# Decayed key-value scan mixing, then a Hadamard-based normalised gated feed-forward layer

A Trainium2 kernel in raw Bass, and a series of changes to it. Each change is traced through the code, then its result is given.

The eight batches are worked in four groups of two; 32 product slots (four groups times `JT` = 8) carry the feed-forward part, and each compute engine runs a list of extra stages between those slots. The tensor engine makes the key transposes, the `fwht` and `ones` sums, the `m` weight transforms and the gate, up and down products. The scalar engine takes exponentials, logarithms, SiLU and the rounded high parts; the vector and Pool engines do scans, Newton steps and most of the low parts. The PSUM banks `UG`, `OD`, `KZ`, `FX` and `VB` are reused for different results, and every hand-over between engines rests on a semaphore count such as `a_ready`, `m_lo` or `f_scaled`.

## The inputs

The reference program's inputs, by name, type and shape:

~~~text
x: float32 [8, 128, 256]
ctx_2048: float32 [8, 128, 256]
g_xattn: float32 [1]
g_ffn: float32 [1]
L0_xattn_w: float32 [256]
L0_xattn_u: float32 [256]
L0_ffn_SU_ug: float32 [256]
L0_ffn_SU_dp: float32 [1024]
L0_ffn_Wscale_ug: float32 [2048]
L0_ffn_Wscale_dp: float32 [256]
L0_ffn_W_up: float32 [1024, 256]
L0_ffn_W_gate: float32 [1024, 256]
L0_ffn_W_down: float32 [256, 1024]
~~~

## The kernel

This version passes the check below. Parts that the changes do not touch are left out, as marked.

~~~python
from contextlib import ExitStack
import concourse.bass as bass
from concourse import mybir
F32 = mybir.dt.float32
F32R = mybir.dt.float32r
ALU = mybir.AluOpType
ACT = mybir.ActivationFunctionType
P = 128
NB = 8
C = 256
INTER = 1024
CT = C // P
JT = INTER // P
GB = 2
NG = NB // GB
GT = GB * P
GROUPS = ((0,), (1,), (2,), (3,))
LAST = len(GROUPS) - 1
SLOTS = len(GROUPS) * JT
EPS = 1e-5
C_MAX, C_MIN = 56.0, -50.0
M_NEG, M_POS = 0.45, 0.05
SCALE_DP = INTER ** -0.5
V_W, V_U, V_SUG, V_SDP, V_SUP, V_SGATE, V_WDP, V_GATE = 0, 2, 4, 6, 14, 22, 30, 32
NV = 34
WARM = GT
NBANKS = 4
LAG = 6
TAIL = 3
WHOLE = (0, 1)
HELD = (0, 1)
RING = 4
NM = JT // 2
PE_STAGES = {
    -1: [("warm", 9), ("keys", 0), ("warm", 5), ("center", 0), ("w", 0), ("warm", 2), ("x_part", 0), ("w_rest", 0), ("w", 1), ("w", 2),
        ("w_rest", 1), ("w", 3), ("y_part", 0), ("keys", 1), ("w_rest", 2), ("ones", 0), ("w_rest", 3), ("warm_kz", 9)],
    0: [("keys", 2)],
    1: [("m", 0)],
    2: [("m", 1)],
    3: [("fwht", 1), ("m", 2)],
    4: [("keys", 3), ("m", 3), ("ones", 1)],
    9: [("fwht", 2)],
    12: [("ones", 2)],
    16: [("fwht", 3)],
    18: [("ones", 3)],
}
ACT_STAGES = {
    -1: [("setup", 0), ("own", 0), ("decay", 0), ("keys", 0), ("ratio", 0), ("signs", 0), ("center", 0), ("recip", 0), ("w_hi", 0), ("w_lo", 0), ("w_hi", 1),
        ("w_hi", 2), ("w_lo", 1), ("w_hi", 3), ("w_hi", 4), ("ve1", 2), ("square", 0), ("ve1", 3), ("keys", 1), ("rstd2", 0), ("norm1", 2), ("f_hi", 0),
        ("w_lo", 2), ("recip", 1), ("w_lo", 3), ("w_hi", 5), ("keys", 2)],
    1: [("m_hi", 0), ("w_hi", 6)],
    2: [("m_hi", 1), ("w_hi", 7)],
    3: [("square", 1), ("m_hi", 2)],
    4: [("exp_block", (("recip", 2), ("m_hi", 3), ("rstd2", 1), ("keys", 3))), ("f_hi", 1)],
    6: [("x_hi", 2)],
    9: [("square", 2)],
    12: [("exp_block", (("rstd2", 2), ("recip", 3))), ("f_hi", 2)],
    14: [("x_hi", 3)],
    16: [("square", 3)],
    18: [("exp_block", (("rstd2", 3),)), ("f_hi", 3)],
}
DVE_STAGES = {
    -1: [("stats1", 0), ("setup_rows", 0), ("norm1", 0), ("setup_shift", 0), ("stats1", 1), ("outs", 0), ("scan_a", 0), ("mix_den", 0),
        ("av", 0), ("scan_av", 0), ("mix_num", 0), ("estimate", 0), ("newton", 0), ("stats1", 2), ("stats1", 3),
        ("scan_a", 1), ("root", 0), ("f_scaled", 0), ("mix_den", 1), ("f_lo", 0), ("av", 1), ("scan_av", 1), ("mix_num", 1),
        ("estimate", 1), ("newton", 1), ("x1", 1)],
    0: [("scan_a", 2), ("mix_den", 2)],
    1: [("m_lo", 0)],
    2: [("m_lo", 1)],
    3: [("scan_av", 2), ("m_lo", 2), ("mix_num", 2)],
    4: [("m_lo", 3), ("root", 1), ("f_scaled", 1), ("f_lo", 1), ("estimate", 2), ("newton", 2)],
    5: [("x1", 2)],
    6: [("scan_a", 3), ("x_lo", 2)],
    8: [("mix_den", 3), ("scan_av", 3)],
    9: [("mix_num", 3)],
    12: [("root", 2), ("f_scaled", 2), ("f_lo", 2), ("estimate", 3)],
    13: [("newton", 3), ("x1", 3)],
    14: [("x_lo", 3)],
    18: [("root", 3), ("f_scaled", 3), ("f_lo", 3)],
}
POOL_STAGES = {
    -1: [("rstd1", 0), ("rstd1", 1), ("fly", 0), ("fly", 1), ("error", 0), ("norm1", 1), ("fly", 2), ("rstd1", 2), ("fly", 3), ("rstd1", 3),
        ("fly", 4), ("fly", 6), ("fly", 5), ("fly", 7), ("w_lo", 4), ("error", 1), ("w_lo", 5), ("av", 2), ("norm1", 3)],
    1: [("w_lo", 6)],
    2: [("w_lo", 7)],
    3: [("error", 2)],
    5: [("av", 3)],
    6: [("x1_first", 0)],
    9: [("sum", 2)],
    11: [("error", 3)],
    16: [("sum", 3)],
}
def stages(table):
    return [part for q in range(-1, SLOTS) for item in table.get(q, []) for part in (item[1] if item[0] == "exp_block" else (item,))]
def places(table, name):
    return [g for n, g in stages(table) if n == name]
def group(q):
    return q // JT
def width(q):
    return GT * len(GROUPS[group(q)])
FILLS = []
# ... lines 102 to 105 left out
INDEX = {item: n for n, item in enumerate(FILLS)}
HALVES = [item for item in FILLS if item[0] in ("gate", "up")]
FILLED = {item: n + 1 for n, item in enumerate(HALVES)}
W_HI, M_HI = (places(ACT_STAGES, n) for n in ("w_hi", "m_hi"))
W_FULL, W_REST = (places(PE_STAGES, n) for n in ("w", "w_rest"))
X_HI = places(ACT_STAGES, "x_hi")
M_FULL = places(PE_STAGES, "m")
SHARED = ("norm1", "av", "error", "w_lo", "m_lo", "fly", "x_lo")
ON_DVE = {n: places(DVE_STAGES, n) for n in SHARED}
ON_POOL = {n: places(POOL_STAGES, n) for n in SHARED}
ON_ACT = {n: places(ACT_STAGES, n) for n in SHARED}
def build(nc, x, xt, ct, rows, consts, weights, w_down, out):
    with ExitStack() as stack:
        def sb(name, shape, dt=F32):
            return stack.enter_context(nc.sbuf_tensor(name, shape, dt))
        def bank(name):
            return stack.enter_context(nc.psum_tensor(name, [P, 512], F32))
        def sem(name):
            return stack.enter_context(nc.semaphore(name))
        X = sb("X", [P, NB, C])
        XT = sb("XT", [P, NG, CT, GT])
        V = sb("V", [P, NG, CT, GB, P])
        VR = sb("VR", [1, C])
        HI = sb("HI", [P, 3 * P + NV])
        STEP = sb("STEP", [P, GT])
        STEPR = sb("STEPR", [P, GT], F32R)
        WPLUS = sb("WPLUS", [P, C], F32R)
        TG = sb("TG", [P, 2])
        DEC, SUMU, CUR, RATIO, MPOS, NEGM, OUTS = (sb(n, [P, CT]) for n in ("DEC", "SUMU", "CUR", "RATIO", "MPOS", "NEGM", "OUTS"))
        NHALF = sb("NHALF", [P, GB])
        EPSC = sb("EPSC", [P, 1])
        ONES = sb("ONES", [P, P])
        MEAN, OWN = (sb(n, [P, P], F32R) for n in ("MEAN", "OWN"))
        GG = sb("GG", [P, CT, CT, P], F32R)
        AT = sb("AT", [P, CT, CT, P], F32R)
        D0 = sb("D0", [P, CT, GB, P])
        ALPHA = sb("ALPHA", [P, JT])
        WN = sb("WN", [P, 2, JT, C])
        WTH = sb("WTH", [P, 2, JT, CT, P], F32R)
        WTL = sb("WTL", [P, 2, JT, CT, P], F32R)
        DN = sb("DN", [P, JT, C])
        NI = sb("NI", [P, P], F32R)
        DB = sb("DB", [P, JT, C])
        MH = sb("MH", [P, JT, C], F32R)
        ML = sb("ML", [P, JT, C], F32R)
# ... lines 151 to 153 left out
        EA = sb("EA", [P, NG - len(HELD), CT, GB, P])
        SQ = sb("SQ", [P, CT * GT + 1])
        SP_ = sb("SP_", [P, CT * GT + 1])
        YT = sb("YT", [P, CT, GT])
        DEN, R0 = (sb(n, [P, 2, CT, GB, P]) for n in ("DEN", "R0"))
        XH = sb("XH", [P, CT, GT], F32R)
        XL = sb("XL", [P, CT, GT], F32R)
        FSQ = sb("FSQ", [P, CT, GT])
        FSUM = sb("FSUM", [P, GT])
        RR, RB = (sb(n, [P, GT]) for n in ("RR", "RB"))
        FN = sb("FN", [P, CT, GT])
        FH = sb("FH", [P, NG, CT, GT], F32R)
        FL = sb("FL", [P, NG, CT, GT], F32R)
        S = sb("S", [P, RING * GT])
        H = sb("H", [P, RING * GT])
        HH = sb("HH", [P, JT, 2 * GT], F32R)
        HL = sb("HL", [P, JT, 2 * GT], F32R)
        UG = [bank(f"UG{i}") for i in range(NBANKS)]
        OD = bank("OD")
        KZ = bank("KZ")
        FX = bank("FX")
        VB = bank("VB")
        HAD, NEG, IDENT, VT = HI[:, 0:P], HI[:, P:2 * P], HI[:, 2 * P:3 * P], HI[:, 3 * P:3 * P + NV]
# ... lines 177 to 199 left out
        def arrival(g):
            return min(g, 2)
        def total(g, t):
            if g == LAST:
                return (FX, VB)[t][:, 0:GT * len(GROUPS[g])]
            return (OD, KZ)[g % 2][:, t * GT:(t + 1) * GT]
        def fill(item):
            if item[0] == "m":
                return (KZ, VB, OD, OD)[M_FULL.index(item[1])]
            return UG[INDEX[item] % NBANKS]
        def ring(tile, q):
            n, places = width(q), RING * GT // width(q)
            return tile[:, q % places * n:(q % places + 1) * n]
        def before(q):
            return q - RING
        def gate_part(q):
            return fill(("up", q))[:, 0:GT] if width(q) == GT else fill(("gate", q))[:, :]
        def up_part(q):
            return fill(("up", q))[:, GT:2 * GT] if width(q) == GT else fill(("up", q))[:, :]
        def wait_bank_free(eng, item):
            if item[0] == "m":
                k = M_FULL.index(item[1])
                if k == 0:
                    eng.wait_ge(a_ready, 3)
                elif k == 1:
                    eng.wait_ge(e_ready, 3)
                elif k == 2:
                    eng.wait_ge(x1_ready, 1)
                else:
                    wait_shared(eng, "m_lo", M_FULL[2])
                return
            n = INDEX[item] - NBANKS
# ... lines 232 to 239 left out
        def wait_shared(eng, name, *items):
            for on, done in ((ON_DVE, by_dve), (ON_POOL, by_pool), (ON_ACT, by_act)):
                counts = [on[name].index(n) + 1 for n in items if n in on[name]]
                if counts:
                    eng.wait_ge(done[name], max(counts))
        def w_part(tile, n):
            m, j = n % 2, 2 * (n // 2)
            return tile[:, m, j:j + 2, :, :].rearrange("p j t q -> p (j t q)")
        def n_part(n):
            return WN[:, n % 2, 2 * (n // 2):2 * (n // 2) + 2, :].rearrange("p j c -> p (j c)")
        def m_part(tile, a):
            return tile[:, 2 * a:2 * a + 2, :].rearrange("p j c -> p (j c)")
        def exps(g):
            if g in HELD:
                return OD[:, :].rearrange("p (t b q) -> p t b q", t=CT, b=GB)
            return EA[:, g - len(HELD), :, :, :]
        def values(g):
            if g in HELD:
                return OD[:, :].rearrange("p (t b q) -> p t b q", t=CT, b=GB)
            return V[:, g, :, :, :]
        def states(tile):
            return tile[:, 0:CT * GT].rearrange("p (t b q) -> p t b q", t=CT, b=GB)
        def lanes(tile):
            return tile.rearrange("p t b q -> p (t b) q")
        def normalise(eng, g, done):
            eng.wait_ge(rstd1, g + 1)
            for b in range(GB):
                n = GB * g + b
                i = eng.tensor_scalar(X[:, n, :], X[:, n, :], MV1[:, n, 0:1], RS1[:, n:n + 1], ALU.subtract, ALU.mult)
            i.then_inc(done, 1)
        def multiply_values(eng, g, done):
            eng.wait_ge(ctx_in[arrival(g)], 16)
            if g in HELD:
                eng.wait_ge(den_ready, g + 1)
            else:
                eng.wait_ge(a_ready, g + 1)
            eng.tensor_tensor(lanes(values(g)), lanes(exps(g)), lanes(V[:, g, :, :, :]), ALU.mult).then_inc(done, 1)
        def reciprocal_error(eng, g, done):
            eng.wait_ge(r0_ready, g + 1)
            eng.tensor_tensor(lanes(DEN[:, g % 2, :, :, :]), lanes(DEN[:, g % 2, :, :, :]), lanes(R0[:, g % 2, :, :, :]), ALU.mult).then_inc(done, 1)
        def split_weight(eng, n, done):
            eng.wait_ge(w_hi, W_HI.index(n) + 1)
            src = fill(("w", n))[:, :] if n in W_FULL else n_part(n)
            eng.tensor_tensor(w_part(WTL, n), src, w_part(WTH, n).bitcast(F32), ALU.subtract).then_inc(done, 1)
        def split_x1(eng, g, done):
            eng.wait_ge(x_hi, X_HI.index(g) + 1)
            if X_HI.index(g):
                eng.wait_ge(f_full, g)
            eng.tensor_tensor(XL[:, :, :], XT[:, g, :, :], XH[:, :, :].bitcast(F32), ALU.subtract).then_inc(done, 1)
        def fly(eng, n, done):
            level, h, sign = n // 4, n // 2 % 2, n % 2
            half = slice(h * JT // 2, (h + 1) * JT // 2)
            if level:
                wait_shared(eng, "fly", 2 * h, 2 * h + 1)
                s, d = (a[:, half, :].rearrange("p (two r) c -> p two (r c)", two=2) for a in (DB, DN))
                eng.tensor_tensor(d[:, sign, :], s[:, 0, :], s[:, 1, :], ALU.subtract if sign else ALU.add).then_inc(done, 1)
            else:
                eng.wait_ge(down_in, 16)
                s, d = (a[:, half, :].rearrange("p (i two) c -> p i two c", two=2) for a in (DN, DB))
                eng.tensor_tensor(d[:, :, sign, :], s[:, :, 0, :], s[:, :, 1, :], ALU.subtract if sign else ALU.add).then_inc(done, 1)
        block = stack.enter_context(nc.Block())
        @block.sync
        def _(sp):
            def load_x(i):
                b = slice(GB * i, GB * (i + 1) if i < 2 else NB)
                sp.dma_start(X[:, b, :], x[:, b, :]).then_inc(x_in[i], 16)
            def load_xt(i):
                g = slice(i, i + 1 if i < 2 else NG)
                sp.dma_start(XT[:, g, :, :], xt[:, g, :, :]).then_inc(xt_in[i], 16)
            def load_ctx(i):
                g = slice(i, i + 1 if i < 2 else NG)
                sp.dma_start(V[:, g, :, :, :], ct[:, g, :, :, :]).then_inc(ctx_in[i], 16)
            def load_w(m, h):
                j = slice(h * JT // 2, (h + 1) * JT // 2)
                sp.dma_start(WN[:, m, j, :], weights[:, m, j, :]).then_inc(w_in[m, h], 16)
            load_x(0)
            sp.dma_start(VR[:, :], rows).then_inc(row_in, 16)
            sp.dma_start(HI[:, :], consts).then_inc(const_in, 16)
            load_x(1)
            load_ctx(0)
            sp.dma_start(DN[:, :, :], w_down).then_inc(down_in, 16)
            load_w(0, 0)
            load_xt(0)
            load_w(1, 0)
            load_x(2)
            load_w(0, 1)
            load_w(1, 1)
            load_ctx(1)
            load_xt(1)
            load_ctx(2)
            load_xt(2)
            for g in range(LAST):
                sp.wait_ge(out_ready, CT * (g + 1))
                sp.dma_start(out[:, g, :, :], XT[:, g, :, :]).then_inc(stored, 16)
            for t in range(CT):
                sp.wait_ge(out_ready, CT * LAST + t + 1)
                sp.dma_start(out[:, GROUPS[LAST][0]:NG, t, :], XT[:, GROUPS[LAST][0]:NG, t, :]).then_inc(stored, 16)
            sp.wait_ge(stored, 16 * (LAST + CT))
        @block.gpsimd
        def _(pool):
            pool.memset(ONES[:, :], 1.0 / C).then_inc(ones_set, 1)
            pool.memset(WPLUS[:, :].bitcast(F32), 0.0).then_inc(plus_clear, 1)
            pool.iota(STEP[:, :].rearrange("p (b q) -> p b q", b=GB), [[0, GB], [-1, P]], 0, 0, allow_small_or_imprecise_dtypes=True).then_inc(steps_set, 1)
            pool.wait_ge(steps_set, 1)
            pool.tensor_copy(STEPR[:, :], STEP[:, :]).then_inc(steps_r, 1)
            pool.memset(D0[:, :, :, :], 0.0).then_inc(d_clear, 1)
            pool.memset(NHALF[:, :], -0.5).then_inc(half, 1)
            pool.memset(MEAN[:, :].bitcast(F32), -1.0 / C).then_inc(ones_set, 1)
            pool.memset(SQ[:, 0:1], 0.0).then_inc(pads, 1)
            pool.memset(SP_[:, 0:1], 0.0).then_inc(pads, 1)
            pool.memset(EPSC[:, :], EPS * C).then_inc(eps_set, 1)
            def stage(name, g):
                if name == "rstd1":
                    pool.wait_ge(half, 1)
                    pool.wait_ge(ve1, g + 1)
                    pool.tensor_tensor(RS1[:, GB * g:GB * (g + 1)], VE1[:, GB * g:GB * (g + 1)], NHALF[:, :], ALU.pow).then_inc(rstd1, 1)
                elif name == "fly":
                    fly(pool, g, by_pool["fly"])
                elif name == "x1_first":
                    pool.wait_ge(f_full, 1)
                    pool.tensor_tensor(XT[:, 0, :, :], XT[:, 0, :, :], YT[:, :, :], ALU.add).then_inc(x1_first, 1)
                elif name == "norm1":
                    normalise(pool, g, by_pool["norm1"])
                elif name == "w_lo":
                    split_weight(pool, g, by_pool["w_lo"])
                elif name == "av":
                    multiply_values(pool, g, by_pool["av"])
                elif name == "error":
                    reciprocal_error(pool, g, by_pool["error"])
                elif name == "x_lo":
                    split_x1(pool, g, by_pool["x_lo"])
                elif name == "sum":
                    pool.wait_ge(squared, CT + g)
                    if g > 2:
                        pool.wait_ge(v_full, g)
                    pool.tensor_tensor(FSUM[:, :], FSQ[:, 0, :], FSQ[:, 1, :], ALU.add).then_inc(summed, 1)
            for q in range(-1, SLOTS):
                if q >= 0:
                    n = width(q)
                    pool.wait_ge(h_hi, q + 1)
                    pool.tensor_tensor(HL[:, q % JT, 0:n], ring(H, q), HH[:, q % JT, 0:n].bitcast(F32), ALU.subtract).then_inc(h_lo, 1)
                for name, g in POOL_STAGES.get(q, []):
                    stage(name, g)
        @block.scalar
        def _(act):
            def stage(name, g):
# ... lines 386 to 418 left out
                elif name == "norm1":
# ... lines 420 to 423 left out
                    for b in range(GB):
                        n = GB * g + b
                        act.wait_ge(shifted, GB * ON_ACT["norm1"].index(g) + b + 1)
                        i = act.activation(X[:, n, :], X[:, n, :], ACT.Identity, scale=RS1[:, n:n + 1], bias=NMR[:, n:n + 1])
                    i.then_inc(by_act["norm1"], 1)
                elif name == "keys":
                    act.wait_ge(k_turned, g + 1)
# ... lines 431 to 434 left out
                    for t in range(CT):
                        i = act.activation(exps(g)[:, t, :, :], KZ[:, t * GT:(t + 1) * GT].rearrange("p (b q) -> p b q", b=GB),
                                           ACT.Exp, bias=NEGM[:, t:t + 1])
                    i.then_inc(a_ready, 1)
                elif name == "recip":
                    act.wait_ge(den_ready, g + 1)
                    if g > 1:
                        act.wait_ge(y0_ready, g - 1)
                        wait_shared(act, "error", g - 2)
                    act.activation(R0[:, g % 2, :, :, :], DEN[:, g % 2, :, :, :], ACT.Ln).then_inc(ln_ready, 1)
                    act.wait_ge(ln_ready, g + 1)
# ... lines 446 to 451 left out
                elif name == "w_hi":
                    if g in W_FULL:
                        act.wait_ge(w_full, W_FULL.index(g) + 1)
                        src = fill(("w", g))[:, :]
                    else:
                        act.wait_ge(w_in[g % 2, 1], 16)
                        src = n_part(g)
                    act.activation(w_part(WTH, g), src, ACT.Copy).then_inc(w_hi, 1)
                elif name == "w_lo":
                    act.wait_ge(w_left, W_REST.index(g) + 1)
                    act.activation(w_part(WTL, g), fill(("w", g))[:, :], ACT.Copy).then_inc(by_act["w_lo"], 1)
                elif name == "m_hi":
                    act.wait_ge(m_full, M_FULL.index(g) + 1)
                    act.activation(m_part(MH, g), fill(("m", g))[:, :], ACT.Copy).then_inc(m_hi, 1)
                elif name == "x_hi":
                    act.wait_ge(x1_ready, g)
                    if X_HI.index(g):
                        act.wait_ge(f_full, g)
                    act.activation(XH[:, :, :], XT[:, g, :, :], ACT.Copy).then_inc(x_hi, 1)
                elif name == "square":
                    act.wait_ge(f_full, g + 1)
# ... lines 473 to 482 left out
                elif name == "rstd2":
                    act.wait_ge(v_full, g + 1)
                    if g == 0:
                        act.wait_ge(eps_set, 1)
                    act.activation(RR[:, :], VB[:, 0:GT], ACT.Ln, bias=EPSC[:, 0:1]).then_inc(log_ready, 1)
                    act.wait_ge(log_ready, g + 1)
                    if g:
                        act.wait_ge(e_ready, 3 * g)
                    act.activation(RR[:, :], RR[:, :], ACT.Exp, scale=-0.5).then_inc(rr_ready, 1)
                elif name == "f_hi":
                    for t in range(CT):
                        act.wait_ge(f_scaled, CT * g + t + 1)
                        act.activation(FH[:, g, t, :], FN[:, t, :], ACT.Copy).then_inc(f_hi, 1)
            def hi(q):
                n = width(q)
                act.wait_ge(h_ready, q + 1)
                act.activation(HH[:, q % JT, 0:n], ring(H, q), ACT.Copy).then_inc(h_hi, 1)
            def gate(q):
                j = q % JT
                if q == 0:
                    act.preload_act_table_set("silu_and_others")
                if before(q) >= 0:
                    act.wait_ge(h_ready, before(q) + 1)
                act.wait_ge(filled, FILLED["up" if width(q) == GT else "gate", q])
                act.activation(ring(S, q), gate_part(q), ACT.Silu, scale=VT[:, V_SGATE + j:V_SGATE + j + 1]).then_inc(silu_ready, 1)
                if q:
                    hi(q - 1)
# ... lines 510 to 516 left out
        def _(dve):
            def setup_rows():
                dve.wait_ge(row_in, 16)
                dve.wait_ge(plus_clear, 1)
                dve.tensor_scalar(WPLUS[0:1, :], VR[:, :], 0.0, None, ALU.max).then_inc(wplus, 1)
                dve.wait_ge(wplus, 1)
                dve.scalar_tensor_tensor(out=WPLUS[32:33, :], in0=VR[:, :], scalar=0.0, in1=WPLUS[0:1, :].bitcast(F32),
                                         op0=ALU.max, op1=ALU.subtract).then_inc(wplus, 1)
                dve.wait_ge(const_in, 16)
                dve.tensor_scalar(DEC[:, :], VT[:, V_W:V_W + CT], 0.0, None, ALU.min).then_inc(decay_low, 1)
            def setup_shift():
                dve.wait_ge(const_in, 16)
                dve.scalar_tensor_tensor(out=SUMU[:, :], in0=VT[:, V_W:V_W + CT], scalar=0.0, in1=VT[:, V_U:V_U + CT],
                                         op0=ALU.max, op1=ALU.add).then_inc(c_ready, 1)
                dve.wait_ge(c_ready, 1)
                dve.tensor_scalar(CUR[:, :], SUMU[:, :], C_MAX, C_MIN, ALU.min, ALU.max).then_inc(c_ready, 1)
                dve.wait_ge(c_ready, 2)
                dve.tensor_scalar(MPOS[:, :], CUR[:, :], 0.0, -M_POS, ALU.max, ALU.mult).then_inc(m_ready, 1)
                dve.wait_ge(m_ready, 1)
                dve.scalar_tensor_tensor(out=NEGM[:, :], in0=CUR[:, :], scalar=-M_NEG, in1=MPOS[:, :], op0=ALU.mult, op1=ALU.add).then_inc(m_ready, 1)
            def scan(tile, g, steps, done):
                dve.tensor_tensor_scan(tile[:, 1:CT * GT + 1], D0[:, :, :, :].rearrange("p t b q -> p (t b q)"), steps,
                                       0.0, ALU.mult, ALU.add).then_inc(done, 1)
                dve.wait_ge(done, 2 * g + 1)
                dve.memset(tile[:, P:CT * GT:P], 0.0).then_inc(done, 1)
            def stage(name, g):
                if name == "setup_rows":
# ... lines 544 to 569 left out
                elif name == "scan_a":
                    dve.wait_ge(decay_set, CT)
                    dve.wait_ge(pads, 2)
                    if g:
                        dve.wait_ge(den_ready, g)
                    dve.wait_ge(a_ready, g + 1)
                    scan(SQ, g, OD[:, :] if g in HELD else EA[:, g - len(HELD), :, :, :].rearrange("p t b q -> p (t b q)"), scanned_a)
                elif name == "scan_av":
                    if g:
                        dve.wait_ge(num_ready, g)
                    wait_shared(dve, "av", g)
                    scan(SP_, g, OD[:, :] if g in HELD else V[:, g, :, :, :].rearrange("p t b q -> p (t b q)"), scanned_v)
                elif name == "mix_den":
# ... lines 583 to 609 left out
                elif name == "newton":
                    wait_shared(dve, "error", g)
                    dve.wait_ge(y0_ready, g + 1)
                    y = lanes(values(g)) if g else YT[:, :, :].rearrange("p t (b q) -> p (t b) q", q=P)
                    dve.scalar_tensor_tensor(out=y, in0=lanes(DEN[:, g % 2, :, :, :]), scalar=2.0, in1=lanes(values(g)),
                                             op0=ALU.subtract, op1=ALU.mult).then_inc(y_ready, 1)
                elif name == "x1":
                    dve.wait_ge(y_ready, g + 1)
                    dve.wait_ge(tanh_gate, 1)
                    dve.wait_ge(xt_in[arrival(g)], 16)
                    xg = XT[:, g, :, :].rearrange("p t (b q) -> p (t b) q", q=P)
                    dve.scalar_tensor_tensor(out=xg, in0=lanes(values(g)), scalar=TG[:, 0:1], in1=xg, op0=ALU.mult, op1=ALU.add).then_inc(x1_ready, 1)
                elif name == "x_lo":
                    split_x1(dve, g, by_dve["x_lo"])
                elif name == "root":
                    var = VB[:, 0:GT]
                    dve.wait_ge(rr_ready, g + 1)
                    dve.scalar_tensor_tensor(out=var, in0=var, scalar=EPS * C, in1=RR[:, :], op0=ALU.add, op1=ALU.mult).then_inc(e_ready, 1)
                    dve.wait_ge(e_ready, 3 * g + 1)
                    dve.tensor_tensor(var, var, RR[:, :], ALU.mult).then_inc(e_ready, 1)
                    dve.wait_ge(e_ready, 3 * g + 2)
                    dve.scalar_tensor_tensor(out=RB[:, :], in0=var, scalar=3.0, in1=RR[:, :], op0=ALU.subtract, op1=ALU.mult).then_inc(e_ready, 1)
                elif name == "f_scaled":
                    dve.wait_ge(e_ready, 3 * g + 3)
                    if g:
                        dve.wait_ge(f_hi, CT * g)
                        dve.wait_ge(f_lo, g)
                    for t in range(CT):
                        dve.scalar_tensor_tensor(out=FN[:, t, :], in0=FX[:, t * GT:(t + 1) * GT], scalar=-0.5, in1=RB[:, :],
                                                 op0=ALU.mult, op1=ALU.mult).then_inc(f_scaled, 1)
                elif name == "f_lo":
                    dve.wait_ge(f_hi, CT * (g + 1))
                    dve.tensor_tensor(FL[:, g, :, :], FN[:, :, :], FH[:, g, :, :].bitcast(F32), ALU.subtract).then_inc(f_lo, 1)
                elif name == "fly":
                    fly(dve, g, by_dve["fly"])
                elif name == "w_lo":
                    split_weight(dve, g, by_dve["w_lo"])
                elif name == "m_lo":
                    dve.wait_ge(m_hi, M_HI.index(g) + 1)
                    dve.tensor_tensor(m_part(ML, g), fill(("m", g))[:, :], m_part(MH, g).bitcast(F32), ALU.subtract).then_inc(by_dve["m_lo"], 1)
            def out_of(g, t):
                xg = XT[:, GROUPS[g][0]:GROUPS[g][-1] + 1, t, :]
                dve.wait_ge(down_full, g + 1 if g < LAST else LAST + 1 + t)
                if g == 0:
                    dve.wait_ge(x1_first, 1)
                dve.scalar_tensor_tensor(out=xg, in0=total(g, t).rearrange("p (g n) -> p g n", n=GT), scalar=OUTS[:, t:t + 1], in1=xg,
                                         op0=ALU.mult, op1=ALU.add).then_inc(out_ready, 1)
            def hidden(q):
                j, n = q % JT, width(q)
                dve.wait_ge(silu_ready, q + 1)
                if n > GT:
                    dve.wait_ge(filled, FILLED["up", q])
                if q == 0:
                    dve.wait_ge(alpha, 1)
                    dve.wait_ge(outs, 1)
                if before(q) >= 0:
                    dve.wait_ge(h_lo, before(q) + 1)
                dve.scalar_tensor_tensor(out=ring(H, q), in0=ring(S, q), scalar=ALPHA[:, j:j + 1], in1=up_part(q),
                                         op0=ALU.mult, op1=ALU.mult).then_inc(h_ready, 1)
# ... lines 669 to 675 left out
                    stage(name, g)
            for t in range(CT):
                out_of(LAST, t)
        @block.tensor
        def _(pe):
            def stage(name, g):
                if name in ("warm", "warm_kz"):
                    pe.wait_ge(ones_set, 1)
                    if name == "warm_kz":
                        pe.wait_ge(a_ready, len(HELD))
                    for _ in range(g):
                        pe.matmul((VB if name == "warm" else KZ)[:, 0:WARM].rearrange("p (k q) -> p k q", q=P), ONES[:, :], ONES[:, :].unsqueeze(1).broadcast_to([P, WARM // P, P]),
                                  start=True, stop=True)
                elif name == "keys":
                    if g == 0:
                        pe.wait_ge(const_in, 16)
                    else:
                        pe.wait_ge(a_ready, g)
                    if g == 3:
                        wait_shared(pe, "m_lo", M_FULL[0])
                    wait_shared(pe, "norm1", g)
                    for t in range(CT):
                        for b in range(GB):
                            pe.matmul(KZ[:, t * GT + b * P:t * GT + (b + 1) * P], X[:, GB * g + b, t * P:(t + 1) * P], IDENT, is_transpose=True,
                                      start=(t == 0 and b == 0), stop=False, skip_group_check=True)
                    if g == 0:
# ... lines 702 to 724 left out
                                          start=(name == "x_part" and o == t == 0), stop=(name == "y_part" and t == CT - 1), skip_group_check=True)
                    if name == "y_part":
                        i.then_inc(f_full, 1)
                elif name == "m":
                    item = ("m", g)
                    wait_bank_free(pe, item)
                    wait_shared(pe, "fly", *(4 + 2 * i + g % 2 for i in range(2)))
                    pe.wait_ge(const_in, 16)
                    for i in range(2):
                        had = NEG if i and g // 2 else HAD
                        n = 4 * i + 2 * (g % 2)
                        a = pe.matmul(fill(item)[:, :], had, DN[:, n:n + 2, :].rearrange("p j c -> p (j c)"), start=(i == 0), stop=(i == 1), skip_group_check=True)
                    a.then_inc(m_full, 1)
                elif name == "w":
                    item, m, j = ("w", g), g % 2, 2 * (g // 2)
                    wait_bank_free(pe, item)
                    pe.wait_ge(const_in, 16)
                    pe.wait_ge(w_in[m, j // NM], 16)
# ... lines 743 to 745 left out
                    i.then_inc(w_full, 1)
                elif name == "w_rest":
                    pe.wait_ge(w_hi, W_HI.index(g) + 1)
                    pe.wait_ge(ni_ready, 1)
                    pe.matmul(fill(("w", g))[:, :], NI[:, :], w_part(WTH, g), start=False, stop=True, skip_group_check=True).then_inc(w_left, 1)
                elif name == "fwht":
                    pe.wait_ge(f_scaled, CT * g)
                    if g in WHOLE:
                        pe.wait_ge(x1_ready, g)
                        for t in range(CT):
                            for o in range(CT):
                                i = pe.matmul(FX[:, o * GT:(o + 1) * GT], AT[:, o, t, :].bitcast(F32), XT[:, g, t, :],
                                              start=(o == t == 0), stop=(t == CT - 1), skip_group_check=True)
                    else:
                        pe.wait_ge(x_hi, X_HI.index(g) + 1)
                        for n, part in enumerate((XH, XL)):
                            if n:
                                wait_shared(pe, "x_lo", g)
                            for o in range(CT):
                                for t in range(CT):
                                    i = pe.matmul(FX[:, o * GT:(o + 1) * GT], AT[:, o, t, :], part[:, t, :],
                                                  start=(n == o == t == 0), stop=(n == 1 and t == CT - 1), skip_group_check=True)
                    i.then_inc(f_full, 1)
                elif name == "ones":
                    if g == 1:
                        pe.wait_ge(squared, CT + 1)
                        wait_shared(pe, "m_lo", M_FULL[1])
                        for t in range(CT):
                            i = pe.matmul(VB[:, 0:GT], ONES[:, :], FSQ[:, t, :], start=(t == 0), stop=(t == CT - 1))
                    elif g:
                        pe.wait_ge(e_ready, 3 * g)
                        pe.wait_ge(summed, g - 1)
                        i = pe.matmul(VB[:, 0:GT], ONES[:, :], FSUM[:, :], start=True, stop=True)
# ... lines 779 to 784 left out
            def up(q):
# ... lines 786 to 793 left out
                if fresh:
                    pe.wait_ge(w_hi, max(W_HI.index(j), W_HI.index(j + 1)) + 1)
                def product(m, w, f, t, start, stop):
                    dst = gate_part(q) if m == 0 else up_part(q)
                    return pe.matmul(dst.rearrange("p (g n) -> p g n", n=GT), w[:, m, j, t, :], f[:, chunks, t, :],
                                     start=start, stop=stop, skip_group_check=True)
                if n == GT:
                    for t in range(CT):
                        if j == 0:
                            pe.wait_ge(f_hi, CT * GROUPS[g][-1] + t + 1)
                        for m in range(2):
                            product(m, WTH, FH, t, t == m == 0, False)
                    if fresh:
                        wait_shared(pe, "w_lo", j, j + 1)
                    for m in range(2):
                        for t in range(CT):
                            product(m, WTL, FH, t, False, False)
                    if j == 0:
                        pe.wait_ge(f_lo, GROUPS[g][-1] + 1)
                    for m in range(2):
                        for t in range(CT):
                            a = product(m, WTH, FL, t, False, t == CT - 1)
                    a.then_inc(filled, 1)
                else:
                    for m in range(2):
                        if m:
                            wait_bank_free(pe, ("up", q))
                        if j == 0 and m == 0:
                            pe.wait_ge(f_hi, CT * (GROUPS[g][-1] + 1))
                        for w, f in ((WTH, FH), (WTL, FH), (WTH, FL)):
                            if j == 0 and m == 0 and f is FL:
                                pe.wait_ge(f_lo, GROUPS[g][-1] + 1)
                            for t in range(CT):
                                a = product(m, w, f, t, w is WTH and f is FH and t == 0, f is FL and t == CT - 1)
                        a.then_inc(filled, 1)
            def down_part(q, t):
                g, j = divmod(q, JT)
                n = width(q)
                for k, (m, h) in enumerate(((MH, HH), (ML, HH), (MH, HL))):
                    a = pe.matmul(total(g, t), m[:, j, t * P:(t + 1) * P], h[:, j, 0:n],
                                  start=(j == 0 and k == 0 and (t == 0 or g == LAST)), stop=(j == JT - 1 and k == 2), skip_group_check=True)
                if j == JT - 1 and (t == CT - 1 or g == LAST):
                    a.then_inc(down_full, 1)
            def down(q):
                g, j = divmod(q, JT)
                pe.wait_ge(h_lo, q + 1)
                if q < JT and j % 2 == 0:
                    wait_shared(pe, "m_lo", j // 2)
                for t in range(CT):
                    if j == 0 and (t == 0 or g == LAST):
                        user = g - 2
                        if g == LAST:
                            if t == 0:
                                pe.wait_ge(f_scaled, CT * NG)
                            else:
                                pe.wait_ge(e_ready, 3 * NG)
                        elif user >= 0:
                            pe.wait_ge(out_ready, CT * (user + 1))
                        elif user == -1:
                            pe.wait_ge(a_ready, NG)
                        else:
                            wait_shared(pe, "m_lo", *M_FULL[2:])
                    down_part(q, t)
            for q in range(-1, SLOTS):
# ... lines 858 to 866 left out
            for q in range(SLOTS - LAG, SLOTS - LAG + TAIL):
                down_part(q, 1)
            pe.wait_ge(h_lo, SLOTS)
            down_part(SLOTS - 1, 0)
            for q in range(SLOTS - LAG + TAIL, SLOTS):
                down_part(q, 1)
def hadamard(n):
    import numpy as np
    h = np.ones((1, 1), np.float32)
    while h.shape[0] < n:
        h = np.block([[h, h], [h, -h]])
    return h
def kernel(**inputs):
# ... lines 880 to 882 left out
    def turned(a):
        return np.ascontiguousarray(np.asarray(a).reshape(NG, GB, P, CT, P).transpose(4, 0, 3, 1, 2).reshape(P, NG, CT, GT))
# ... lines 885 to 901 left out
    args = [nc.dram_tensor(n, a.shape, F32, kind="ExternalInput").ap() for n, a in arrays.items()]
    out = nc.dram_tensor("out_0", (P, NG, CT, GT), F32, kind="ExternalOutput").ap()
# ... lines 904 to 907 left out
~~~

## The check

Each version is built for the chip and then run in the instruction-level simulator with its race detector on. The run must end, and the outputs must be finite and agree with the reference within bounds. A version can fail by a data race (a PSUM bank conflict among them), a semaphore race, a deadlock, NaN or inf, wrong values, a read of memory that it has not written, or a refusal by the build. The simulator fills memory that was never written with NaN and refuses most reads of bytes that still belong to an earlier tile.

## Change 1, to the kernel above

~~~diff
--- before.py
+++ after.py
@@ -25,7 +25,7 @@
 NV = 34
 WARM = GT
 NBANKS = 4
-LAG = 6
+LAG = 7
 TAIL = 3
 WHOLE = (0, 1)
 HELD = (0, 1)
@@ -35,10 +35,10 @@
     -1: [("warm", 9), ("keys", 0), ("warm", 5), ("center", 0), ("w", 0), ("warm", 2), ("x_part", 0), ("w_rest", 0), ("w", 1), ("w", 2),
         ("w_rest", 1), ("w", 3), ("y_part", 0), ("keys", 1), ("w_rest", 2), ("ones", 0), ("w_rest", 3), ("warm_kz", 9)],
     0: [("keys", 2)],
-    1: [("m", 0)],
-    2: [("m", 1)],
-    3: [("fwht", 1), ("m", 2)],
-    4: [("keys", 3), ("m", 3), ("ones", 1)],
+    2: [("m", 0)],
+    3: [("fwht", 1), ("m", 1)],
+    4: [("keys", 3), ("ones", 1), ("m", 2)],
+    5: [("m", 3)],
     9: [("fwht", 2)],
     12: [("ones", 2)],
     16: [("fwht", 3)],
@@ -48,10 +48,11 @@
     -1: [("setup", 0), ("own", 0), ("decay", 0), ("keys", 0), ("ratio", 0), ("signs", 0), ("center", 0), ("recip", 0), ("w_hi", 0), ("w_lo", 0), ("w_hi", 1),
         ("w_hi", 2), ("w_lo", 1), ("w_hi", 3), ("w_hi", 4), ("ve1", 2), ("square", 0), ("ve1", 3), ("keys", 1), ("rstd2", 0), ("norm1", 2), ("f_hi", 0),
         ("w_lo", 2), ("recip", 1), ("w_lo", 3), ("w_hi", 5), ("keys", 2)],
-    1: [("m_hi", 0), ("w_hi", 6)],
-    2: [("m_hi", 1), ("w_hi", 7)],
-    3: [("square", 1), ("m_hi", 2)],
-    4: [("exp_block", (("recip", 2), ("m_hi", 3), ("rstd2", 1), ("keys", 3))), ("f_hi", 1)],
+    1: [("w_hi", 6)],
+    2: [("m_hi", 0), ("w_hi", 7)],
+    3: [("square", 1), ("m_hi", 1)],
+    4: [("exp_block", (("recip", 2), ("rstd2", 1), ("m_hi", 2), ("keys", 3))), ("f_hi", 1)],
+    5: [("m_hi", 3)],
     6: [("x_hi", 2)],
     9: [("square", 2)],
     12: [("exp_block", (("rstd2", 2), ("recip", 3))), ("f_hi", 2)],
@@ -65,11 +66,10 @@
         ("scan_a", 1), ("root", 0), ("f_scaled", 0), ("mix_den", 1), ("f_lo", 0), ("av", 1), ("scan_av", 1), ("mix_num", 1),
         ("estimate", 1), ("newton", 1), ("x1", 1)],
     0: [("scan_a", 2), ("mix_den", 2)],
-    1: [("m_lo", 0)],
-    2: [("m_lo", 1)],
-    3: [("scan_av", 2), ("m_lo", 2), ("mix_num", 2)],
-    4: [("m_lo", 3), ("root", 1), ("f_scaled", 1), ("f_lo", 1), ("estimate", 2), ("newton", 2)],
-    5: [("x1", 2)],
+    2: [("m_lo", 0)],
+    3: [("scan_av", 2), ("m_lo", 1), ("mix_num", 2)],
+    4: [("root", 1), ("m_lo", 2), ("f_scaled", 1), ("f_lo", 1), ("estimate", 2), ("newton", 2)],
+    5: [("x1", 2), ("m_lo", 3)],
     6: [("scan_a", 3), ("x_lo", 2)],
     8: [("mix_den", 3), ("scan_av", 3)],
     9: [("mix_num", 3)],
@@ -80,9 +80,9 @@
 }
 POOL_STAGES = {
     -1: [("rstd1", 0), ("rstd1", 1), ("fly", 0), ("fly", 1), ("error", 0), ("norm1", 1), ("fly", 2), ("rstd1", 2), ("fly", 3), ("rstd1", 3),
-        ("fly", 4), ("fly", 6), ("fly", 5), ("fly", 7), ("w_lo", 4), ("error", 1), ("w_lo", 5), ("av", 2), ("norm1", 3)],
-    1: [("w_lo", 6)],
-    2: [("w_lo", 7)],
+        ("fly", 4), ("fly", 6), ("fly", 5), ("fly", 7), ("w_lo", 4), ("error", 1), ("fly", 8), ("w_lo", 5), ("fly", 9), ("av", 2), ("norm1", 3)],
+    1: [("fly", 10), ("w_lo", 6)],
+    2: [("fly", 11), ("w_lo", 7)],
     3: [("error", 2)],
     5: [("av", 3)],
     6: [("x1_first", 0)],
@@ -287,6 +287,11 @@
                 eng.wait_ge(f_full, g)
             eng.tensor_tensor(XL[:, :, :], XT[:, g, :, :], XH[:, :, :].bitcast(F32), ALU.subtract).then_inc(done, 1)
         def fly(eng, n, done):
+            if n >= 8:
+                wait_shared(eng, "fly", 4, 5, 6, 7)
+                s = [DN[:, 4 * i + 2 * (n % 2):4 * i + 2 * (n % 2) + 2, :].rearrange("p j c -> p (j c)") for i in range(2)]
+                eng.tensor_tensor(m_part(DB, n - 8), *s, ALU.subtract if n >= 10 else ALU.add).then_inc(done, 1)
+                return
             level, h, sign = n // 4, n // 2 % 2, n % 2
             half = slice(h * JT // 2, (h + 1) * JT // 2)
             if level:
@@ -769,7 +774,7 @@
                 elif name == "ones":
                     if g == 1:
                         pe.wait_ge(squared, CT + 1)
-                        wait_shared(pe, "m_lo", M_FULL[1])
+                        wait_shared(pe, "m_lo", *M_FULL[1::2])
                         for t in range(CT):
                             i = pe.matmul(VB[:, 0:GT], ONES[:, :], FSQ[:, t, :], start=(t == 0), stop=(t == CT - 1))
                     elif g:
~~~

The change raises `LAG` to 7, moves the `m` stages later, adds `fly` 8 to 11 writing `DB`, and widens the `m_lo` wait in `ones` 1. Two things are to be checked: whether each slot of `HH` and `HL` is rewritten only after the `down_part` calls reading it, and whether every `m_lo` count awaited by `ones` 1 can arrive before the tensor queue passes that wait.

`HH` and `HL` have `JT`, 8, slots indexed `q % JT`, so the first slot to be written a second time is that of q = 8. `LAG = 7` is below 8, and the tail loops up to `SLOTS` cover products 25 to 31, seven different slots. The stop traced next falls in slot 4, before any slot is reused.

`M_FULL` is [0, 1, 2, 3], so `*M_FULL[1::2]` is 1 and 3, and `wait_shared` makes `ones` 1 wait for `m_lo` at 4. Tensor slot 4 lists `("keys", 3), ("ones", 1), ("m", 2)`, and `m` 3 is in slot 5. Ahead of `ones` 1 stand only `m` 0 and `m` 1, so `m_full`, `m_hi` and `m_lo` end at 2. The fourth `m_lo` needs `m_hi` 4, which needs `m_full` 4, which `m` 3 gives from behind `ones` 1.

The vector queue halts sooner still: `root` 1, ahead of `m_lo` 2, waits `rr_ready` 2. `rstd2` 1 on the scalar queue waits `v_full` 2 and reads the `VB` that `ones` 1 fills. Tensor waits for vector, vector for scalar, scalar for tensor.

Verdict: it deadlocks.

Result: the version deadlocked.

~~~text
DeadlockException: Deadlock detected!
simulate(): machine quiescent with 20 timeline(s) still parked — deadlock:
  Core 0: PE waits for DVE, DVE waits for ACT, ACT waits for PE.
  Core 0: PE is stuck at I-1107 (Matmult, kernel.py:779): m_lo_dve (Sem149) is 2 and must be >= 4. DVE I-710 (TensorTensor, kernel.py:654) would add 1, but comes 3 instructions after I-704, where DVE is stuck; 1 more instruction would add to it.
  Core 0: DVE i
~~~

## Change 2, to the kernel above

~~~diff
--- before.py
+++ after.py
@@ -679,12 +679,10 @@
         @block.tensor
         def _(pe):
             def stage(name, g):
-                if name in ("warm", "warm_kz"):
+                if name == "warm":
                     pe.wait_ge(ones_set, 1)
-                    if name == "warm_kz":
-                        pe.wait_ge(a_ready, len(HELD))
                     for _ in range(g):
-                        pe.matmul((VB if name == "warm" else KZ)[:, 0:WARM].rearrange("p (k q) -> p k q", q=P), ONES[:, :], ONES[:, :].unsqueeze(1).broadcast_to([P, WARM // P, P]),
+                        pe.matmul(VB[:, 0:WARM].rearrange("p (k q) -> p k q", q=P), ONES[:, :], ONES[:, :].unsqueeze(1).broadcast_to([P, WARM // P, P]),
                                   start=True, stop=True)
                 elif name == "keys":
                     if g == 0:
@@ -749,7 +747,7 @@
                     pe.wait_ge(ni_ready, 1)
                     pe.matmul(fill(("w", g))[:, :], NI[:, :], w_part(WTH, g), start=False, stop=True, skip_group_check=True).then_inc(w_left, 1)
                 elif name == "fwht":
-                    pe.wait_ge(f_scaled, CT * g)
+                    pe.wait_ge(f_lo, g)
                     if g in WHOLE:
                         pe.wait_ge(x1_ready, g)
                         for t in range(CT):
@@ -844,7 +842,7 @@
                         user = g - 2
                         if g == LAST:
                             if t == 0:
-                                pe.wait_ge(f_scaled, CT * NG)
+                                pe.wait_ge(f_lo, NG)
                             else:
                                 pe.wait_ge(e_ready, 3 * NG)
                         elif user >= 0:
~~~

The change drops the `warm_kz` branch from the tensor engine's `stage`, and makes `fwht` and the last group's first `down` write wait on `f_lo` instead of `f_scaled`. Two things are to be checked: whether `KZ` stays correctly ordered with `warm_kz` still listed in `PE_STAGES`, and whether each awaited `f_lo` count is reached without depending on work queued behind that wait.

`("warm_kz", 9)` now meets `if name == "warm":` and matches none of the printed branches, so it issues no matmul on `KZ`. The next writer in the lists is `keys` 2 in slot 0, which has its own `pe.wait_ge(a_ready, g)` at 2: the exponentials of `keys` 0 and 1 have read the bank. `m` 0 waits `a_ready` 3, and `keys` 3 waits `a_ready` 3 and `m_lo` 0. Each writer carries its own wait, so `KZ` stays ordered.

`f_lo` g waits `f_hi` at `CT * (g + 1)`, and `f_hi` waits `f_scaled` up to the same count. A count of `f_lo` therefore includes the older `f_scaled` count, and `FX` has been read. `fwht` 1 in slot 3 needs one `f_lo`, from the vector list for -1. `fwht` 2 in slot 9 needs two; the second comes in slot 4, fed by `ones` 1 in slot 4. `fwht` 3 in slot 16 needs three, fed by `ones` 2 in slot 12. The last group's first `down` write, product 24, needs `f_lo` 4, fed by `ones` 3 in slot 18. Every source is queued ahead of the wait it serves.

Verdict: it passes the check.

Result: the version passed the check.

## Change 3, to the kernel above

~~~diff
--- before.py
+++ after.py
@@ -38,11 +38,11 @@
     1: [("m", 0)],
     2: [("m", 1)],
     3: [("fwht", 1), ("m", 2)],
-    4: [("keys", 3), ("m", 3), ("ones", 1)],
-    9: [("fwht", 2)],
-    12: [("ones", 2)],
-    16: [("fwht", 3)],
-    18: [("ones", 3)],
+    4: [("m", 3), ("keys", 3), ("ones", 1)],
+    8: [("fwht", 2)],
+    10: [("ones", 2)],
+    13: [("fwht", 3)],
+    15: [("ones", 3)],
 }
 ACT_STAGES = {
     -1: [("setup", 0), ("own", 0), ("decay", 0), ("keys", 0), ("ratio", 0), ("signs", 0), ("center", 0), ("recip", 0), ("w_hi", 0), ("w_lo", 0), ("w_hi", 1),
@@ -52,12 +52,12 @@
     2: [("m_hi", 1), ("w_hi", 7)],
     3: [("square", 1), ("m_hi", 2)],
     4: [("exp_block", (("recip", 2), ("m_hi", 3), ("rstd2", 1), ("keys", 3))), ("f_hi", 1)],
-    6: [("x_hi", 2)],
-    9: [("square", 2)],
-    12: [("exp_block", (("rstd2", 2), ("recip", 3))), ("f_hi", 2)],
-    14: [("x_hi", 3)],
-    16: [("square", 3)],
-    18: [("exp_block", (("rstd2", 3),)), ("f_hi", 3)],
+    7: [("x_hi", 2)],
+    8: [("square", 2)],
+    10: [("exp_block", (("rstd2", 2), ("recip", 3))), ("f_hi", 2)],
+    12: [("x_hi", 3)],
+    13: [("square", 3)],
+    15: [("exp_block", (("rstd2", 3),)), ("f_hi", 3)],
 }
 DVE_STAGES = {
     -1: [("stats1", 0), ("setup_rows", 0), ("norm1", 0), ("setup_shift", 0), ("stats1", 1), ("outs", 0), ("scan_a", 0), ("mix_den", 0),
@@ -68,27 +68,28 @@
     1: [("m_lo", 0)],
     2: [("m_lo", 1)],
     3: [("scan_av", 2), ("m_lo", 2), ("mix_num", 2)],
-    4: [("m_lo", 3), ("root", 1), ("f_scaled", 1), ("f_lo", 1), ("estimate", 2), ("newton", 2)],
-    5: [("x1", 2)],
-    6: [("scan_a", 3), ("x_lo", 2)],
+    4: [("m_lo", 3), ("root", 1), ("f_scaled", 1), ("f_lo", 1)],
+    5: [("estimate", 2)],
+    6: [("newton", 2), ("x1", 2)],
+    7: [("scan_a", 3), ("x_lo", 2)],
     8: [("mix_den", 3), ("scan_av", 3)],
     9: [("mix_num", 3)],
-    12: [("root", 2), ("f_scaled", 2), ("f_lo", 2), ("estimate", 3)],
-    13: [("newton", 3), ("x1", 3)],
-    14: [("x_lo", 3)],
-    18: [("root", 3), ("f_scaled", 3), ("f_lo", 3)],
+    10: [("root", 2), ("f_scaled", 2), ("f_lo", 2), ("estimate", 3)],
+    11: [("newton", 3), ("x1", 3)],
+    12: [("x_lo", 3)],
+    15: [("root", 3), ("f_scaled", 3), ("f_lo", 3)],
 }
 POOL_STAGES = {
     -1: [("rstd1", 0), ("rstd1", 1), ("fly", 0), ("fly", 1), ("error", 0), ("norm1", 1), ("fly", 2), ("rstd1", 2), ("fly", 3), ("rstd1", 3),
         ("fly", 4), ("fly", 6), ("fly", 5), ("fly", 7), ("w_lo", 4), ("error", 1), ("w_lo", 5), ("av", 2), ("norm1", 3)],
     1: [("w_lo", 6)],
     2: [("w_lo", 7)],
-    3: [("error", 2)],
+    4: [("error", 2)],
     5: [("av", 3)],
     6: [("x1_first", 0)],
-    9: [("sum", 2)],
-    11: [("error", 3)],
-    16: [("sum", 3)],
+    8: [("sum", 2)],
+    10: [("error", 3)],
+    13: [("sum", 3)],
 }
 def stages(table):
     return [part for q in range(-1, SLOTS) for item in table.get(q, []) for part in (item[1] if item[0] == "exp_block" else (item,))]
@@ -691,8 +692,6 @@
                         pe.wait_ge(const_in, 16)
                     else:
                         pe.wait_ge(a_ready, g)
-                    if g == 3:
-                        wait_shared(pe, "m_lo", M_FULL[0])
                     wait_shared(pe, "norm1", g)
                     for t in range(CT):
                         for b in range(GB):
@@ -769,7 +768,7 @@
                 elif name == "ones":
                     if g == 1:
                         pe.wait_ge(squared, CT + 1)
-                        wait_shared(pe, "m_lo", M_FULL[1])
+                        wait_shared(pe, "m_lo", *M_FULL[1::2])
                         for t in range(CT):
                             i = pe.matmul(VB[:, 0:GT], ONES[:, :], FSQ[:, t, :], start=(t == 0), stop=(t == CT - 1))
                     elif g:
~~~

The change moves later-group stages to other slots, puts `m` 3 before `keys` 3, drops the `m_lo` wait from `keys` 3, and widens that of `ones` 1. Two things are to be checked: whether `keys` 3 writes `KZ` only after `m_lo` 0 has read it, and whether the new order of stages across the engines leaves no cycle of waits.

`keys` 3 follows `m` 3 in tensor slot 4. `m` 3 has the last branch of `wait_bank_free`, `wait_shared(eng, "m_lo", M_FULL[2])`, a count of 3. Only `m_lo` 0, 1 and 2 can supply it, since `m_lo` 3 needs `m_full` 4 from `m` 3 itself. `m_lo` 0 in turn waits `m_hi` 1, so both readers of `KZ` have finished, and `keys` 3 also keeps `a_ready` 3. The dropped wait was covered.

`ones` 1 now needs `m_lo` 4. `m_lo` 3 opens vector slot 4, ahead of `root` 1; it needs `m_hi` 3, listed ahead of `rstd2` 1 in scalar slot 4; that needs `m` 3, ahead of `ones` 1. No step leads back.

For group 2, `error` 2 is in Pool slot 4, `newton` 2 and `x1` 2 in slot 6, `x_hi` 2 and `x_lo` 2 in slot 7, `fwht`, `square` and `sum` in slot 8, `ones`, `rstd2` and `root` in slot 10. Group 3 takes slots 10, 11, 12, 13 and 15 likewise, and `x_hi` 3 needs `f_full` 3 from `fwht` 2 in slot 8. Each source precedes its waiter, ahead of product 24.

Verdict: it passes the check.

Result: the version passed the check.
